# A change to a kernel

A Trainium2 kernel in raw Bass. Each change is traced through the code before it is run; then its result is given, and at the end why.

## The inputs

From the reference program:

~~~python
kernel_name = 'mk_macaron_d2_jaxref_r8_d034b1'
~~~

The reference program's inputs, by name, type and shape:

~~~text
L0_attn_x: float32 [8, 256, 128]
L0_attn_Wqkv: float32 [384, 128]
L0_attn_Wproj: float32 [128, 128]
L0_attn_bproj: float32 [128]
L0_ffn_norm_g: float32 [128]
L0_ffn_norm_b: float32 [128]
L0_ffn_slot_g: float32 [128]
L0_ffn_slot_b: float32 [128]
L0_ffn_scale: float32 [1]
L0_ffn_slot_embeds: float32 [16, 64, 128]
L0_ffn_Wg: float32 [16, 128, 256]
L0_ffn_bg: float32 [16, 256]
L0_ffn_Wu: float32 [16, 128, 256]
L0_ffn_bu: float32 [16, 256]
L0_ffn_Wd: float32 [16, 256, 128]
L0_ffn_bd: float32 [16, 128]
L1_attn_Wq: float32 [128, 128]
L1_attn_Wk: float32 [128, 128]
L1_attn_Wv: float32 [128, 128]
L1_attn_Wo: float32 [128, 128]
L1_attn_bo: float32 [128]
L1_attn_proj: float32 [16, 32, 8]
L1_ffn_w1_w: float32 [512, 128]
L1_ffn_w1_s: float32 [512]
L1_ffn_w2_w: float32 [512, 128]
L1_ffn_w2_s: float32 [512]
L1_ffn_h1_w: float32 [512, 512]
L1_ffn_h1_s: float32 [512]
L1_ffn_h2_w: float32 [512, 512]
L1_ffn_h2_s: float32 [512]
L1_ffn_w3_w: float32 [128, 512]
L1_ffn_w3_s: float32 [128]
~~~

## The kernel

This version passes the check below. Parts that the changes do not touch are left out, as marked.

~~~python
from contextlib import ExitStack
import concourse.bass as bass
import concourse.mybir as mybir
import numpy as np
ALU = mybir.AluOpType
ACT = mybir.ActivationFunctionType
F32 = mybir.dt.float32
F32R = mybir.dt.float32r
AX_X = mybir.AxisListType.X
P = 128
BATCHES, SEQ, D = 8, 256, 128
TILES = BATCHES * SEQ // P
PER = SEQ // P
EXPERTS, SLOTS, FE = 16, 64, 256
NSLOT = EXPERTS * SLOTS
ST = NSLOT // P
# ... lines 17 to 25 left out
CHUNK = 512
CHUNKS = BATCHES * SEQ // CHUNK
LN_EPS = 1e-5
ATT_EPS = 1e-6
QK_SCALE = HD ** -0.5
LN_STEPS = {"m": 11, "a": 4}
MOE_TOTALS = dict(
    pool=BATCHES * LN_STEPS["m"], turned=BATCHES, kept=BATCHES, zthi=BATCHES, ztlo=BATCHES, rows=BATCHES * PER,
    copied=BATCHES * PER, maxn=BATCHES * PER, columns=BATCHES * 4, maxs=BATCHES * 4,
# ... lines 35 to 40 stand in the diff
    pool=BATCHES * LN_STEPS["a"], turned=BATCHES, zthi=CHUNKS, ztlo=CHUNKS, p1=CHUNKS * HK, p2=CHUNKS * HK,
    silu=CHUNKS * HK, mixed=CHUNKS * HK, mixhi=CHUNKS * HK, prod=2 * CHUNKS * HK, gelu=2 * CHUNKS * HK,
    gelhi=2 * CHUNKS * HK, lo=3 * CHUNKS * HK, p3=CHUNKS, yt=CHUNKS, yp=CHUNKS, added=CHUNKS, mom=BATCHES * 4)
TOTALS = {"m0": MOE_TOTALS, "m1": MOE_TOTALS, "f0": FFN_TOTALS, "f1": FFN_TOTALS}
def as32(ap):
    return ap.bitcast(F32)
def build(nc, ins, out, stages=("m0", "la", "m1", "f0", "fa", "f1")):
    ffns = [st for st in stages if st in ("f0", "f1")]
    before = dict(zip(stages, ("init",) + tuple(stages[:-1])))
    with ExitStack() as ctx:
        def sb(name, shape, dtype=F32, scope=ctx):
            return scope.enter_context(nc.sbuf_tensor(name, shape, dtype))
        sems = {}
        def sem(name):
            stage, _, what = name.partition("_")
            if stage in TOTALS and what != "x":
                name = f"{stage[0]}_{what}"
            if name not in sems:
                sems[name] = ctx.enter_context(nc.semaphore(name))
            return sems[name]
# ... lines 61 to 64 left out
        def plain(eng, value):
            if isinstance(value, int):
# ... lines 67 to 70 left out
        def reached(name, value, eng=None):
            value = value + earlier(name)
            return sem(name), value if eng is None else plain(eng, value)
        def due(value):
            return not isinstance(value, int) or value > 0
# ... lines 76 to 95 left out
        featmask = sb("featmask", [P, VA])
        wqkv = sb("wqkv", [P, 3 * D])
        wproj = sb("wproj", [P, D])
        fw = sb("fw", [P, 4, D])
        proj_bd = sb("proj_bd", [P, HF])
        ffn_s = sb("ffn_s", [P, 4, HK])
        w3_s = sb("w3_s", [P, 2])
# ... lines 103 to 117 stand in the diff
        lnz_s = sb("lnz_s", [P, 2, ST], F32, moe2)
        shift_s = sb("shift_s", [P, 2, ST], F32, moe2)
        shift_hi = sb("shift_hi", [P, 2, ST], F32R, moe2)
# ... lines 121 to 127 stand in the diff
        se_stat = sb("se_stat", [P, ST, 8], F32, moe2)
        se_r = sb("se_r", [P, 2, ST], F32, moe2)
        moe3 = ExitStack()
        comb = sb("comb", [P, BATCHES, ST, SEQ], F32, moe3)
        moe3.close()
        la = ExitStack()
# ... lines 134 to 139 left out
        la.close()
        moe2.close()
        moe.close()
        l1 = ExitStack()
        ffw = sb("ffw", [P, 2 * HID + 2 * HK * HID + HK * D], F32, l1)
        pad = sb("pad", [P, 4 * NSLOT + 8 * SEQ - ffw.shape[1]], F32, l1)
# ... lines 146 to 150 left out
        ffn = ExitStack()
        fz_hi = sb("fz_hi", [P, 2, CHUNK], F32R, ffn)
        fz_lo = sb("fz_lo", [P, 2, CHUNK], F32R, ffn)
        even_hi = sb("even_hi", [P, 2, HK, CHUNK], F32R, ffn)
        even_lo = sb("even_lo", [P, 2, HK, CHUNK], F32R, ffn)
        odd_hi = sb("odd_hi", [P, 2, HK, CHUNK], F32R, ffn)
        odd_lo = sb("odd_lo", [P, 2, HK, CHUNK], F32R, ffn)
        whole = sb("whole", [P, HK, CHUNK], F32, ffn)
# ... lines 159 to 176 left out
        ps = ctx.enter_context(nc.psum_tensor("ps", [P, 8, 512], F32))
# ... lines 178 to 189 left out
        def store_slots(copy, j, p, k):
            for h in range(2):
                col = (h ^ p) * 512 + h * SLOTS
                dst = expert_io[:, 1 + 4 * k:5 + 4 * k, :]
                dst = dst[:, :, j * P + col:j * P + col + SLOTS] if isinstance(j, int) else dst[:, :, bass.ds(j * P + col, SLOTS)]
                last = copy(dst, ps[:, 6 + k, :].rearrange("p (t h s) -> p t h s", t=4, h=2)[:, :, h, :])
            return last
        @block.sync
        def _(sp):
            sp.dma_start(ident[:], ins["ident"]).then_inc(sem("ld_const"), 16)
            sp.dma_start(affine[:], ins["affine"].partition_broadcast(P)).then_inc(sem("ld_affine"), 16)
            for h in range(2):
                sp.dma_start(x[:, h * 8:h * 8 + 8, :],
                             ins["x"].rearrange("(t p) d -> p t d", p=P)[:, h * 8:h * 8 + 8, :]).then_inc(sem(f"ld_x{h}"), 16)
            sp.dma_start(logits[:, 1, 0, :].rearrange("p (t d) -> p t d", t=ST),
                         ins["slot_embeds"].rearrange("(t p) d -> p t d", p=P)).then_inc(sem("ld_se"), 16)
            sp.dma_start(cols[:, 0:3], ins["cols"]).then_inc(sem("ld_se"), 16)
            sp.dma_start(bgu[:].rearrange("p a b c -> p (a b c)"), ins["bgu"]).then_inc(sem("ld_w"), 16)
            sp.dma_start(bd_bc[:], ins["bd"].partition_broadcast(P)).then_inc(sem("ld_w"), 16)
            for dst, name in ((wqkv, "wqkv"), (wproj, "wproj"), (headmask, "headmask"), (featmask, "featmask"),
                              (proj_bd, "proj_bd"), (w3_s[:, 0:1], "w3_s")):
                sp.dma_start(dst[:] if dst is not w3_s else dst, ins[name]).then_inc(sem("ld_w"), 16)
            sp.dma_start(bproj_bc[:], ins["bproj"].partition_broadcast(P)).then_inc(sem("ld_w"), 16)
            sp.dma_start(bo_bc[:], ins["bo"].partition_broadcast(P)).then_inc(sem("ld_w"), 16)
            sp.dma_start(fw[:].rearrange("p a d -> p (a d)"), ins["fw"]).then_inc(sem("ld_w"), 16)
            sp.dma_start(ffn_s[:].rearrange("p a k -> p (a k)"), ins["ffn_s"]).then_inc(sem("ld_w"), 16)
            for st in stages:
# ... lines 217 to 234 stand in the diff
            for c in range(CHUNKS):
                sp.wait_ge(sem(f"{last}_x"), 2 * c + 2)
                sp.dma_start(view[:, 4 * c:4 * c + 4, :], x[:, 4 * c:4 * c + 4, :]).then_inc(sem("stored"), 16)
            sp.wait_ge(sem("stored"), 16 * CHUNKS)
        @block.gpsimd
        def _(pool):
# ... lines 241 to 243 left out
            def slot_scale():
                pool.wait_ge(sem("se_moments"), ST)
                go = Steps("se_scale")
                pool.tensor_scalar(se_r[:, 0, :], se_stat[:, :, 7], LN_EPS, None, ALU.add).then_inc(go.sem, go.step())
                pool.wait_ge(go.sem, go.n)
                pool.tensor_tensor(se_r[:, 1, :], se_r[:, 0, :], half_power[:, 0:ST], ALU.pow).then_inc(go.sem, go.step())
            def norm(st, b, p):
# ... lines 251 to 256 left out
                pool.tensor_tensor(r[:, 0:2], var, eps2[:], ALU.add).then_inc(go.sem, go.step())
# ... lines 258 to 261 left out
                if moe_ln:
                    pool.tensor_tensor(r[:, 4:6], scale, scale, ALU.mult).then_inc(go.sem, go.step())
                    pool.wait_ge(go.sem, plain(pool, go.n))
                    pool.tensor_tensor(r[:, 0:2], r[:, 4:6], var, ALU.mult).then_inc(go.sem, go.step())
                    pool.wait_ge(go.sem, plain(pool, go.n))
                    pool.tensor_scalar(r[:, 4:6], r[:, 0:2], LN_EPS, None, ALU.add).then_inc(go.sem, go.step())
# ... lines 268 to 270 left out
                    pool.tensor_tensor(r[:, 6:8], r[:, 0:2], scale, ALU.mult).then_inc(go.sem, go.step())
# ... lines 272 to 277 left out
                pool.tensor_tensor(z_in[:, p], x[:, batch(b), :],
                                          moments[:, batch(b), 0:1].broadcast_to([P, PER, D]), ALU.subtract).then_inc(go.sem, go.step())
                pool.wait_ge(go.sem, plain(pool, go.n))
                pool.tensor_tensor(z_in[:, p], z_in[:, p], scale.unsqueeze(2).broadcast_to([P, PER, D]), ALU.mult).then_inc(go.sem, go.step())
                if moe_ln:
                    pool.wait_ge(go.sem, plain(pool, go.n))
                    pool.tensor_tensor(z_in[:, p], z_in[:, p],
                                              affine[:, 0:1, :].broadcast_to([P, PER, D]), ALU.mult).then_inc(go.sem, go.step())
                    pool.wait_ge(go.sem, plain(pool, go.n))
                    pool.tensor_tensor(z_in[:, p], z_in[:, p],
                                              affine[:, 1:2, :].broadcast_to([P, PER, D]), ALU.add).then_inc(go.sem, go.step())
            def moe_pool(st):
                def keep(b, p):
                    if due(b - 1):
# ... lines 292 to 294 left out
                def slot_shifts(b, p):
                    if due(b - 1):
# ... lines 297 to 299 left out
                    pool.tensor_tensor(shift_s[:, p], negmax_s[:, p, :], lnz_s[:, p, :], ALU.subtract).then_inc(go.sem, go.step())
# ... lines 301 to 303 left out
                    pool.tensor_tensor(shift_lo[:, p], shift_s[:, p], as32(shift_hi[:, p]), ALU.subtract).then_inc(go.sem, go.step())
# ... lines 305 to 311 left out
                def step(b, j, p, ahead=True):
                    if ahead:
                        norm(st, b + 2, p)
                    if ahead or isinstance(b, int) and b < BATCHES - 1:
                        slot_shifts(b + 1, 1 - p)
                    if ahead:
                        keep(b + 2, p)
                step(0, 0, 0)
# ... lines 320 to 325 stand in the diff
                    moe_pool(st)
                elif st in ("f0", "f1"):
                    for b in range(BATCHES):
                        if b == 4 and st == ffns[0]:
                            if before[st] != "init":
                                pool.wait_ge(sem(f"{before[st]}_x"), BATCHES)
                            pool.wait_ge(sem("ld_ffw"), 16)
                            for n, part in enumerate((slice(H1, H2), slice(H2, ffw.shape[1]))):
                                pool.tensor_scalar(ffw_hi[:, part], ffw[:, part], 1.0, None, ALU.mult).then_inc(sem("deep_w"), 1)
                                pool.wait_ge(sem("deep_w"), 2 * n + 1)
                                pool.tensor_tensor(ffw_lo[:, part], ffw[:, part], as32(ffw_hi[:, part]), ALU.subtract).then_inc(sem("deep_w"), 1)
# ... lines 337 to 340 left out
        def _(pe):
            def turn(dst, src):
                return pe.transpose(dst, src, ident[:])
            def three(dst, a_hi, a_lo, b_hi, b_lo, start, stop):
                pe.matmul(dst, a_hi, b_lo, start=start, stop=False, skip_group_check=True)
                pe.matmul(dst, a_lo, b_hi, start=False, stop=False, skip_group_check=True)
                return pe.matmul(dst, a_hi, b_hi, start=False, stop=stop, skip_group_check=True)
# ... lines 348 to 353 left out
            def moe_tensor(st):
# ... lines 355 to 359 left out
                def rows(b, p):
                    pe.wait_ge(*reached(f"{st}_zthi", b + 1))
                    pe.wait_ge(*reached(f"{st}_ztlo", b + 1))
                    for i in range(PER):
                        if i == 1:
                            if due(b - 1):
                                pe.wait_ge(*reached(f"{st}_slots_a", b - 1))
                            if due(b - 1):
                                pe.wait_ge(*reached(f"{st}_slots_b", b - 1))
# ... lines 369 to 409 left out
                if st == "m0":
                    for t in range(ST):
                        pe.wait_ge(sem("se_norm"), t + 1)
                        turn(ps[:, t // 4, t % 4 * P:t % 4 * P + P], logits[:, 1, 0, t * D:t * D + D]).then_inc(sem("se_turned"), 1)
                    pe.wait_ge(sem("se_ready"), 2)
                    pe.wait_ge(sem("dve_const"), 1)
                rows(0, 0)
# ... lines 417 to 422 left out
                def step(b, j, p, ahead=True, last=False):
                    if not last:
                        rows(b + 1, 1 - p)
# ... lines 426 to 431 left out
                    if ahead:
                        tokens(b + 2, p)
                    if not last:
                        shift(b + 1, 1 - p)
                step(0, 0, 0)
                looped(pe, step, 1, BATCHES - 3)
                step(BATCHES - 3, 2, 1)
# ... lines 439 to 464 stand in the diff
                pe.wait_ge(*reached(f"{st}_slots_b", BATCHES))
                def pair(t):
                    up(t * 2 + 1, t, 1)
                    down(t * 2, t, 0)
                    up(t * 2 + 2, t + 1, 0)
                    down(t * 2 + 1, t, 1)
                up(0, 0, 0)
                pair(0)
                with pe.Fori(1, ST - 1) as t:
                    pair(t)
                up(EXPERTS - 1, ST - 1, 1)
                down(EXPERTS - 2, ST - 1, 0)
                down(EXPERTS - 1, ST - 1, 1)
                def combine(b, j, p):
                    pe.wait_ge(*reached(f"{st}_staged_a", b + 1))
                    pe.wait_ge(*reached(f"{st}_staged_b", b + 1))
                    if due(b - 1):
                        pe.wait_ge(*reached(f"{st}_x", b - 1))
                    for i in range(PER):
                        for t in range(ST):
                            w = logits[:, p].rearrange("p i (t n) -> p (i t) n", t=ST // PER)
                            mm = pe.matmul(ps[:, 2 * p + i, 0:OW - 1], w[:, t, i * P:i * P + P],
                                           expert_io[:, t, b * OW:b * OW + OW - 1] if isinstance(b, int) else
                                           expert_io[:, t, bass.ds(b * OW, OW - 1)],
                                           start=t == 0, stop=t == ST - 1)
                        mm.then_inc(sem(f"{st}_combined"), 1)
                pe.wait_ge(*reached(f"{st}_eo", EXPERTS * 2))
                pe.wait_ge(*reached(f"{st}_sums", ST))
                pe.wait_ge(*reached(f"{st}_gelu", EXPERTS * 2))
# ... lines 494 to 549 left out
            def ffn_tensor(st):
# ... lines 551 to 555 left out
                def gated(c, q, os):
# ... lines 557 to 559 left out
                    for o in os:
                        r = o % 2
                        for which in range(2):
# ... lines 563 to 565 left out
                            elif n >= 2:
                                pe.wait_ge(*reached(f"{st}_silu" if which == 0 else f"{st}_mixed", n - 1))
                            w = slice(which * HID + o * P, which * HID + o * P + P)
                            three(ps[:, 2 * r + which, :], ffw_hi[:, w], ffw_lo[:, w], fz_hi[:, q, :], fz_lo[:, q, :], True, True)\
                                .then_inc(sem(f"{st}_p1" if which == 0 else f"{st}_p2"), 1)
# ... lines 571 to 575 left out
                def hidden(j, layer, q):
                    pe.wait_ge(*reached(f"{st}_lo", ((j * 3 + layer - 1) * 2 + q) * HK + HK))
                    hi, lo = ((even_hi, even_lo), (odd_hi, odd_lo))[layer - 1]
                    for o in range(HK):
                        if layer == 1 and q == 0 and j > 0:
                            pe.wait_ge(*reached(f"{st}_yt", 2 * j))
                            pe.wait_ge(*reached(f"{st}_added", 2 * j))
                        elif layer == 1 and q == 0:
                            pe.wait_ge(*reached(f"{st}_ztlo", 2))
                        elif layer == 1:
                            pe.wait_ge(*reached(f"{st}_mixed", (j * 2 + 2) * HK))
                        else:
                            pe.wait_ge(*reached(f"{st}_gelu", (j * 4 + q) * HK + o + 1))
                        deep(ps[:, (4, 0)[q] + o, :], (W12, H1)[layer - 1], HID, o, hi[:, q], lo[:, q]).then_inc(sem(f"{st}_prod"), 1)
# ... lines 590 to 712 left out
        def _(act):
            def moe_scalar(st):
                def tokens(b, p):
                    act.wait_ge(*reached(f"{st}_turned", b + 1))
                    act.copy(zt_hi[:, p, :], ps[:, 4, 0:SEQ]).then_inc(sem(f"{st}_zthi"), 1)
# ... lines 718 to 724 left out
                def sums(b, p, ks):
                    for k in ks:
# ... lines 727 to 729 left out
                        for h in range(2):
                            t = 2 * k + h
                            last = act.activation(junk[:, 2 * (k % 2) + h, :], ps[:, k, h * SEQ:h * SEQ + SEQ], ACT.Exp,
                                                  bias=negmax_s[:, p, t:t + 1], accum_out=zsum_s[:, p, t:t + 1])
# ... lines 734 to 737 left out
                def dispatch(b, p):
                    for i in range(PER):
                        act.wait_ge(*reached(f"{st}_sub", b * 2 + (i + 1)))
                        act.activation(logits[:, p, i, :], logits[:, p, i, :], ACT.Exp).then_inc(sem(f"{st}_disp"), 1)
                def weights(b, p):
                    for k in range(4):
                        act.wait_ge(*reached(f"{st}_shifted", b * 4 + (k + 1)))
                        dst = comb[:, b, 2 * k:2 * k + 2, :] if isinstance(b, int) else comb[:, bass.ds(b, 1), 2 * k:2 * k + 2, :].rearrange("p a t n -> p (a t) n")
                        act.activation(dst, ps[:, k, :].rearrange("p (t n) -> p t n", t=2), ACT.Exp).then_inc(sem(f"{st}_comb"), 1)
                def slots_out(b, j, p):
                    act.wait_ge(*reached(f"{st}_slots", b + 1))
                    store_slots(act.copy, j, p, 0).then_inc(sem(f"{st}_slots_a"), 1)
# ... lines 750 to 758 left out
                def step(b, j, p, ahead=True, last=False):
# ... lines 760 to 765 left out
                    slots_out(b, j, p)
                    if ahead:
                        tokens(b + 2, p)
                    if not last:
                        weights(b + 1, 1 - p)
                step(0, 0, 0)
                looped(act, step, 1, BATCHES - 3)
# ... lines 773 to 778 stand in the diff
                        if due((e - 1) * 2 + (f + 1)):
# ... lines 780 to 791 stand in the diff
                    src = comb[:, b, 0:ST // 2, :] if isinstance(b, int) else comb[:, bass.ds(b, 1), 0:ST // 2, :].rearrange("p a t n -> p (a t) n")
                    act.copy(logits[:, p, 0, :].rearrange("p (t n) -> p t n", t=ST // 2), src).then_inc(sem(f"{st}_staged_a"), 1)
                all_batches(act, stage)
            def linear_attention_scalar(st):
                def first(b, p):
                    B = 4 * p
                    act.wait_ge(*reached(f"{st}_turned", b + 1))
                    act.copy(la_zt[:, p, :], ps[:, B + 2, 0:SEQ]).then_inc(sem(f"{st}_zt"), 1)
                    act.wait_ge(*reached(f"{st}_vp", b + 1))
                    act.copy(la_v[:, p, :, 0:D], ps[:, B + 1, 0:SEQ].rearrange("p (i d) -> p i d", i=PER)).then_inc(sem(f"{st}_v"), 1)
                    act.wait_ge(*reached(f"{st}_min", b + 1))
                    act.activation(la_min[:, p, :], la_min[:, p, :], ACT.Exp).then_inc(sem(f"{st}_exp"), 1)
                act.wait_ge(*reached(f"{st}_vones", 1))
                all_batches(act, lambda b, j, p: first(b, p))
            def ffn_scalar(st):
                def tokens(c, q):
                    act.wait_ge(*reached(f"{st}_turned", 2 * c + 2))
                    act.copy(fz_hi[:, q, :], ps[:, 6 + q, :]).then_inc(sem(f"{st}_zthi"), 1)
# ... lines 810 to 819 left out
                def high(n):
                    c, o = n // HK, n % HK
                    act.wait_ge(*reached(f"{st}_mixed", n + 1))
                    act.copy(even_hi[:, c % 2, o, :], whole[:, o, :]).then_inc(sem(f"{st}_mixhi"), 1)
                def gelus(j, layer, q):
                    for o in range(HK):
                        n = (j * 4 + (layer - 1) * 2 + q) * HK + o
                        act.wait_ge(*reached(f"{st}_prod", n + 1))
                        act.wait_ge(*reached(f"{st}_lo", ((j * 3 + layer) * 2 + q - 1) * HK + o + 1))
                        act.activation(whole[:, o, :], ps[:, (4, 0)[q] + o, :], ACT.Gelu, scale=ffn_s[:, 1 + layer, o:o + 1])\
                            .then_inc(sem(f"{st}_gelu"), 1)
# ... lines 831 to 835 left out
                if st == ffns[0]:
                    act.wait_ge(sem("ld_ffw"), 16)
                    for part in (slice(0, W12), slice(W12, H1)):
                        act.copy(ffw_hi[:, part], ffw[:, part]).then_inc(sem("first_w_hi"), 1)
# ... lines 840 to 855 left out
            def favor_scalar(st):
                def tokens(b, p):
                    act.wait_ge(*reached(f"{st}_turned", b + 1))
                    act.copy(fa_zt[:, p, :], ps[:, 1, 0:SEQ]).then_inc(sem(f"{st}_zt"), 1)
# ... lines 860 to 870 left out
                def turned(b, p):
                    for i in range(PER):
                        act.wait_ge(*reached(f"{st}_phitp", b * 2 + (i + 1)))
                        act.copy(fa_phit[:, p, i].rearrange("p g n -> p (g n)"), ps[:, i, :]).then_inc(sem(f"{st}_phit"), 1)
                def outputs(b, p):
                    act.wait_ge(*reached(f"{st}_otp", b + 1))
                    act.copy(fa_ot[:, p, :], ps[:, 0, 0:SEQ]).then_inc(sem(f"{st}_ot"), 1)
# ... lines 878 to 907 left out
        def _(dve):
            def after(st, b):
# ... lines 910 to 912 left out
                for i in range(PER):
                    src = x[:, b * PER + i, :] if isinstance(b, int) else x[:, bass.ds(b * PER + i, 1), :].rearrange("p a d -> p (a d)")
                    dve.bn_stats(bn6[:, i, :], src).then_inc(go.sem, go.step())
# ... lines 916 to 925 left out
            def moe_vector(st):
# ... lines 927 to 941 left out
                def subtract(b, p):
                    dve.wait_ge(*reached(f"{st}_spread", b + 1))
                    for i in range(PER):
                        dve.tensor_tensor(logits[:, p, i, :], logits[:, p, i, :],
                                          ps[:, 4:6, :].rearrange("p h n -> p (h n)"), ALU.add).then_inc(sem(f"{st}_sub"), 1)
                def slots_out(b, j, p):
                    dve.wait_ge(*reached(f"{st}_slots", b + 1))
                    store_slots(dve.tensor_copy, j, p, 1).then_inc(sem(f"{st}_slots_b"), 1)
                def swapped_slots():
# ... lines 951 to 955 left out
                    for h in range(2):
                        dve.tensor_tensor(swapped[1][:, :, 1 - h, :], pairs[:, :, h, :],
                                          as32(swapped[0][:, :, 1 - h, :]), ALU.subtract).then_inc(sem("se_ready"), 1)
# ... lines 959 to 968 left out
                def step(b, j, p, ahead=True, last=False):
                    if not last:
                        max_n(b + 1, 1 - p, 0)
                    subtract(b, p)
# ... lines 973 to 976 left out
                    if ahead:
                        tokens(b + 2, p)
                step(0, 0, 0)
                looped(dve, step, 1, BATCHES - 3)
                step(BATCHES - 3, 2, 1)
                step(BATCHES - 2, 3, 0, False)
                step(BATCHES - 1, 3, 1, False, True)
                def mix(e, p):
# ... lines 985 to 995 stand in the diff
                        rows = slice(half * 64, half * 64 + 64)
                        block_t = expert_io[rows, t, :] if isinstance(t, int) else expert_io[rows, bass.ds(t, 1), :].rearrange("p a n -> p (a n)")
                        dst = block_t.rearrange("p (j q o) -> p q j o", q=2, o=OW)[:, half ^ p, :, 0:D]
                        bias = bd_bc[rows, e:e + 1, :] if isinstance(e, int) else bd_bc[rows, bass.ds(e, 1), :]
                        dve.tensor_tensor(dst, ps[rows, 4 + p, :].rearrange("p (j o) -> p j o", o=D),
                                          bias.broadcast_to([64, BATCHES // 2, D]), ALU.add).then_inc(sem(f"{st}_eo"), 1)
                dve.wait_ge(sem("dve_two"), 1)
                def sum_columns(t):
                    block_t = expert_io[:, t, :] if isinstance(t, int) else expert_io[:, bass.ds(t, 1), :].rearrange("p a n -> p (a n)")
# ... lines 1005 to 1007 left out
                with dve.Fori(0, ST - 1) as t:
# ... lines 1009 to 1013 left out
                mix(EXPERTS - 1, 1)
                outputs(EXPERTS - 2, ST - 1, 0)
                outputs(EXPERTS - 1, ST - 1, 1)
                sum_columns(ST - 1)
                def stage(b, j, p):
                    if due((b - 1) * 2):
                        dve.wait_ge(*reached(f"{st}_combined", (b - 1) * 2))
                    src = comb[:, b, ST // 2:ST, :] if isinstance(b, int) else comb[:, bass.ds(b, 1), ST // 2:ST, :].rearrange("p a t n -> p (a t) n")
                    dve.tensor_copy(logits[:, p, 1, :].rearrange("p (t n) -> p t n", t=ST // 2), src).then_inc(sem(f"{st}_staged_b"), 1)
                def residual(b, j, p):
# ... lines 1024 to 1028 left out
                    for i in range(PER):
                        tile = b * PER + i
                        xt = x[:, tile, :] if isinstance(b, int) else x[:, bass.ds(tile, 1), :].rearrange("p a d -> p (a d)")
                        dve.scalar_tensor_tensor(xt, ps[:, 2 * p + i, 0:D], zcol[:, p, i:i + 1], xt, ALU.mult, ALU.add).then_inc(go.sem, go.step())
# ... lines 1033 to 1040 left out
            def linear_attention_vector(st):
# ... lines 1042 to 1048 left out
                def sums(b, p):
                    B = 4 * p
                    dve.wait_ge(*reached(f"{st}_kvp", b + 1))
                    dve.tensor_tensor(la_kv[:, p, 0, :], ps[:, B + 1, SEQ:SEQ + D], headmask[:], ALU.mult).then_inc(sem(f"{st}_kv"), 1)
                    dve.tensor_scalar(la_kv[:, p, 1, :], headmask[:], ps[:, B + 1, SEQ + D:SEQ + D + 1], None, ALU.mult)\
                        .then_inc(sem(f"{st}_kv"), 1)
                def divide(b, p):
# ... lines 1056 to 1058 left out
                    dve.tensor_scalar(den, ps[:, 4 * p + 3, SEQ:2 * SEQ], ATT_EPS, None, ALU.add).then_inc(go.sem, go.step())
# ... lines 1060 to 1062 left out
                    dve.tensor_tensor(la_o[:, p, 0, :], ps[:, 4 * p + 3, 0:SEQ], den, ALU.mult).then_inc(go.sem, go.step())
                def residual(b, p):
# ... lines 1065 to 1067 left out
                    dve.tensor_tensor(tmp, ps[:, 4 * p + 2, SEQ:2 * SEQ].rearrange("p (i d) -> p i d", i=PER),
                                      bproj_bc[:].unsqueeze(1).broadcast_to([P, PER, D]), ALU.add).then_inc(go.sem, go.step())
                    dve.wait_ge(go.sem, go.n)
                    xb = x[:, batch(b), :]
                    dve.tensor_tensor(xb, xb, tmp, ALU.add).then_inc(go.sem, go.step())
# ... lines 1073 to 1089 left out
            def ffn_vector(st):
                def tokens(c, q):
                    dve.wait_ge(*reached(f"{st}_zthi", c + 1))
                    dve.tensor_tensor(fz_lo[:, q, :], ps[:, 6 + q, :], as32(fz_hi[:, q, :]), ALU.subtract).then_inc(sem(f"{st}_ztlo"), 1)
                def low(hi, lo, o):
                    dve.tensor_tensor(lo[:, o, :], whole[:, o, :], as32(hi[:, o, :]), ALU.subtract).then_inc(sem(f"{st}_lo"), 1)
                def mixes(c, q, os):
                    for o in os:
# ... lines 1098 to 1103 left out
                        dve.scalar_tensor_tensor(whole[:, o, :], ps[:, 2 * (o % 2) + 1, :], ffn_s[:, 1, o:o + 1], silu_out[:, o % 2, :],
                                                 ALU.mult, ALU.mult).then_inc(sem(f"{st}_mixed"), 1)
# ... lines 1106 to 1127 left out
                if st == ffns[0]:
                    for n, part in enumerate((slice(0, W12), slice(W12, H1))):
                        dve.wait_ge(sem("first_w_hi"), n + 1)
                        dve.tensor_tensor(ffw_lo[:, part], ffw[:, part], as32(ffw_hi[:, part]), ALU.subtract).then_inc(sem("first_w_lo"), 1)
# ... lines 1132 to 1152 left out
            def favor_vector(st):
# ... lines 1154 to 1160 left out
                def shifts(b, p):
# ... lines 1162 to 1165 left out
                    dve.tensor_tensor(cc[:, 1, :], ps[:, 3, NORMS:NORMS + 4 * HEADS], cc[:, 0, :], ALU.add).then_inc(go.sem, go.step())
                def subtract(b, p, n):
                    dve.wait_ge(*reached(f"{st}_maxs", b * 5 + 5))
                    for a in (2 - 2 * n, 3 - 2 * n):
                        dve.tensor_tensor(fa_phi[:, p, a, :].rearrange("p (h m) -> p h m", m=FEAT),
                                          ps[:, 4 + a, :].rearrange("p (h m) -> p h m", m=FEAT),
                                          fa_c[:, p, 1, a * HEADS:a * HEADS + HEADS].unsqueeze(2).broadcast_to([P, HEADS, FEAT]),
                                          ALU.subtract).then_inc(sem(f"{st}_sub"), 1)
                def guards(b, p):
                    for n in range(2):
                        dve.wait_ge(*reached(f"{st}_exp", b * 2 + (n + 1)))
                        phi = fa_phi[:, p, 2 - 2 * n:4 - 2 * n].rearrange("p a f -> p (a f)")
                        dve.tensor_scalar(phi, phi, ATT_EPS, None, ALU.add).then_inc(sem(f"{st}_phi"), 1)
                def sums(b, p):
                    dve.wait_ge(*reached(f"{st}_kvp", b + 1))
                    dve.tensor_tensor(fa_kv[:, p], ps[:, 3, SEQ:SEQ + FG * VA].rearrange("p (g v) -> p g v", g=FG),
                                      featmask[:].unsqueeze(1).broadcast_to([P, FG, VA]), ALU.mult).then_inc(sem(f"{st}_kv"), 1)
                def divide(b, p):
# ... lines 1184 to 1187 left out
                    dve.tensor_scalar(den, num[:, :, :, VA - 4:VA], ATT_EPS * FEAT, None, ALU.add).then_inc(go.sem, go.step())
# ... lines 1189 to 1196 left out
                def residual(b, p):
                    dve.wait_ge(*reached(f"{st}_yp", b + 1))
                    dve.tensor_tensor(fa_y[:, p], ps[:, 0, SEQ:2 * SEQ].rearrange("p (i d) -> p i d", i=PER),
                                      bo_bc[:].unsqueeze(1).broadcast_to([P, PER, D]), ALU.add).then_inc(sem(f"{st}_yout"), 1)
# ... lines 1201 to 1203 left out
                    dve.tensor_tensor(xb, xb, fa_y[:, p], ALU.add).then_inc(go.sem, go.step())
# ... lines 1205 to 1230 left out
            if "m0" in stages:
                dve.wait_ge(sem("ld_se"), 32)
                go = Steps("se_steps")
                for k in range(2):
                    dve.tensor_tensor(cols[:, 3 + k:4 + k], cols[:, k:k + 1], cols[:, 2:3], ALU.mult).then_inc(go.sem, go.step())
                for t in range(ST):
                    dve.bn_stats(se_stat[:, t, 0:6], logits[:, 1, 0, t * D:t * D + D]).then_inc(go.sem, go.step())
# ... lines 1238 to 1241 left out
            if "m0" in stages:
                dve.wait_ge(sem("se_scale"), 2)
                dve.wait_ge(sem("se_moments"), ST)
                for t in range(ST):
                    row = logits[:, 1, 0, t * D:t * D + D]
                    dve.tensor_scalar(row, row, se_stat[:, t, 6:7], se_r[:, 1, t:t + 1], ALU.subtract, ALU.mult).then_inc(sem("se_norm"), 1)
                flat = logits[:, 0, 0, :]
                for k in range(2):
                    dve.wait_ge(sem("se_turned"), 4 * k + 4)
                    dve.tensor_scalar(flat[:, k * 512:k * 512 + 512], ps[:, k, :], cols[:, 3:4], cols[:, 4:5], ALU.mult, ALU.add).then_inc(go.sem, go.step())
# ... lines 1252 to 1254 left out
                dve.tensor_tensor(se_lo[:, 0, :], flat, as32(se_hi[:, 0, :]), ALU.subtract).then_inc(sem("se_ready"), 1)
            if stages[0] != "m0":
                moments_of((4, 5, 6, 7))
            for st in stages:
# ... lines 1259 to 1262 left out
                if st == "f0":
                    dve.tensor_scalar(w3_s[:, 1:2], w3_s[:, 0:1], 0.5, None, ALU.mult).then_inc(sem("w3_half"), 1)
                {"m": moe_vector, "l": linear_attention_vector, "f": ffn_vector}[st[0]](st) if st != "fa" else favor_vector(st)
def arrange(a):
    f = np.float32
    t = lambda m: np.ascontiguousarray(np.transpose(m))
    rows = lambda m, k: np.ascontiguousarray(m.reshape(k, P, -1).transpose(1, 0, 2).reshape(P, -1))
# ... lines 1270 to 1310 left out
~~~

## The check

Each version is built for the chip and then run in the instruction-level simulator with its race detector on. The run must end, and the outputs must be finite and agree with the reference within bounds. A version can fail by a data race, a semaphore race, a deadlock, NaN or inf, wrong values, a read of memory that it has not written, or a refusal by the build. The simulator fills memory that was never written with NaN and refuses most reads of bytes that still belong to an earlier tile.

## Change 1, to the kernel above

~~~diff
--- before.py
+++ after.py
@@ -35,6 +35,7 @@
     zs=BATCHES * 4, lnz=BATCHES, shift=BATCHES * 3, spread=BATCHES, sub=BATCHES * PER,
     disp=BATCHES * PER, shifted=BATCHES * 4, comb=BATCHES * 4, slots=BATCHES, slots_a=BATCHES, slots_b=BATCHES,
     wgu0=EXPERTS // 2 * 16, wgu1=EXPERTS // 2 * 16, wd0=EXPERTS // 2 * 16, wd1=EXPERTS // 2 * 16, gate=EXPERTS * 2, up=EXPERTS * 2, gelu=EXPERTS * 2, h=EXPERTS * 2,
+    guhi=EXPERTS * 2, gulo=EXPERTS * 2, dhi=EXPERTS, dlo=EXPERTS, hhi=EXPERTS * 2, hlo=EXPERTS * 2,
     down=EXPERTS, eo=EXPERTS * 2, sums=ST, staged_a=BATCHES, staged_b=BATCHES, combined=BATCHES * PER,
     steps=BATCHES * 4, mom=BATCHES * 4)
 FFN_TOTALS = dict(
@@ -103,15 +104,25 @@
         moe = ExitStack()
         se_hi = sb("se_hi", [P, 2, NSLOT], F32R, moe)
         se_lo = sb("se_lo", [P, 2, NSLOT], F32R, moe)
-        zt_hi = sb("zt_hi", [P, 2, SEQ], F32R, moe)
-        zt_lo = sb("zt_lo", [P, 2, SEQ], F32R, moe)
-        junk = sb("junk", [P, 4, SEQ], F32, moe)
+        first_phase = ExitStack()
+        zt_hi = sb("zt_hi", [P, 2, SEQ], F32R, first_phase)
+        zt_lo = sb("zt_lo", [P, 2, SEQ], F32R, first_phase)
+        junk = sb("junk", [P, 4, SEQ], F32, first_phase)
+        first_phase.close()
+        es_hi = sb("es_hi", [P, 2, CHUNK], F32R, moe)
+        es_lo = sb("es_lo", [P, 2, CHUNK], F32R, moe)
         moe2 = ExitStack()
         expert_io = sb("expert_io", [P, ST + 1, BATCHES * OW], F32, moe2)
         bd_bc = sb("bd_bc", [P, EXPERTS, D], F32, moe2)
         wx = sb("wx", [P, 2, 3 * FE], F32, moe2)
         bgu = sb("bgu", [P, 2, EXPERTS, 2], F32, moe2)
-        logits = sb("logits", [P, 2, PER, NSLOT], F32, moe2)
+        others = ExitStack()
+        logits = sb("logits", [P, 2, PER, NSLOT], F32, others)
+        others.close()
+        hm_hi = sb("hm_hi", [P, 2, 2, CHUNK], F32R, moe2)
+        hm_lo = sb("hm_lo", [P, 2, 2, CHUNK], F32R, moe2)
+        wx_hi = sb("wx_hi", [P, 2, 3 * FE], F32R, moe2)
+        wx_lo = sb("wx_lo", [P, 2, 3 * FE], F32R, moe2)
         negmax_n = sb("negmax_n", [P, 2, PER], F32R, moe2)
         negmax_s = sb("negmax_s", [P, 2, ST], F32, moe2)
         zsum_s = sb("zsum_s", [P, 2, ST], F32, moe2)
@@ -121,7 +132,7 @@
         shift_lo = sb("shift_lo", [P, 2, ST], F32R, moe2)
         z_slots = sb("z_slots", [P, 2, PER, D], F32, moe2)
         gate = sb("gate", [P, 2, CHUNK], F32, moe2)
-        hmid = sb("hmid", [P, 2, 2, CHUNK], F32, moe2)
+        hmid = sb("hmid", [P, 2, CHUNK], F32, moe2)
         affine = sb("affine", [P, 2, D], F32, moe2)
         cols = sb("cols", [P, 6], F32, moe2)
         zcol = sb("zcol", [P, 2, PER], F32, moe2)
@@ -217,18 +228,18 @@
                 if st[0] == "m":
                     for p in range(2):
                         if st == "m1":
-                            sp.wait_ge(*reached("m0_down", EXPERTS))
+                            sp.wait_ge(*reached("m0_dlo", EXPERTS))
                         sp.dma_start(wx[:, p, 0:2 * FE], ins["wx"][p, :, 0:2 * FE]).then_inc(sem(f"{st}_wgu{p}"), 16)
                         sp.dma_start(wx[:, p, 2 * FE:], ins["wx"][p, :, 2 * FE:]).then_inc(sem(f"{st}_wd{p}"), 16)
                     with sp.Fori(0, EXPERTS // 2 - 1) as t:
                         for p in range(2):
-                            sp.wait_ge(*reached(f"{st}_up", t * 4 + (2 * p + 2)))
+                            sp.wait_ge(*reached(f"{st}_gulo", t * 4 + (2 * p + 2)))
                             sp.dma_start(wx[:, p, 0:2 * FE], ins["wx"][t * 2 + (p + 2), :, 0:2 * FE]).then_inc(sem(f"{st}_wgu{p}"), 16)
-                            sp.wait_ge(*reached(f"{st}_down", t * 2 + (p + 1)))
+                            sp.wait_ge(*reached(f"{st}_dlo", t * 2 + (p + 1)))
                             sp.dma_start(wx[:, p, 2 * FE:], ins["wx"][t * 2 + (p + 2), :, 2 * FE:]).then_inc(sem(f"{st}_wd{p}"), 16)
                 if st == "f0":
                     if "m1" in stages:
-                        sp.wait_ge(*reached("m1_slots", BATCHES))
+                        sp.wait_ge(*reached("m1_down", EXPERTS))
                     sp.dma_start(ffw[:], ins["ffw"]).then_inc(sem("ld_ffw"), 16)
             last = stages[-1]
             view = out.rearrange("(t p) d -> p t d", p=P)
@@ -320,6 +331,21 @@
                 looped(pool, step, 1, BATCHES - 3)
                 step(BATCHES - 3, 2, 1)
                 step(BATCHES - 2, 3, 0, False)
+                def low_halves(e, t, p):
+                    src = expert_io[:, t + 1, p * CHUNK:p * CHUNK + CHUNK] if isinstance(t, int) else \
+                        expert_io[:, bass.ds(t + 1, 1), p * CHUNK:p * CHUNK + CHUNK].rearrange("p a n -> p (a n)")
+                    gu, down = slice(0, 2 * FE), slice(2 * FE, 3 * FE)
+                    pool.wait_ge(*reached(f"{st}_guhi", e * 2 + 1, pool))
+                    pool.tensor_tensor(wx_lo[:, p, gu], wx[:, p, gu], as32(wx_hi[:, p, gu]), ALU.subtract).then_inc(sem(f"{st}_gulo"), 1)
+                    pool.wait_ge(*reached(f"{st}_guhi", e * 2 + 2, pool))
+                    pool.tensor_tensor(es_lo[:, p, :], src, as32(es_hi[:, p, :]), ALU.subtract).then_inc(sem(f"{st}_gulo"), 1)
+                    pool.wait_ge(*reached(f"{st}_dhi", e + 1, pool))
+                    pool.tensor_tensor(wx_lo[:, p, down], wx[:, p, down], as32(wx_hi[:, p, down]), ALU.subtract).then_inc(sem(f"{st}_dlo"), 1)
+                low_halves(0, 0, 0)
+                low_halves(1, 0, 1)
+                with pool.Fori(1, ST) as t:
+                    low_halves(t * 2, t, 0)
+                    low_halves(t * 2 + 1, t, 1)
             for st in stages:
                 if st[0] == "m":
                     pool.wait_ge(sem("ld_affine"), 16)
@@ -439,26 +465,25 @@
                 step(BATCHES - 2, 3, 0, False)
                 step(BATCHES - 1, 3, 1, False, True)
                 def up(e, t, p):
-                    pe.wait_ge(*reached(f"{st}_wgu{p}", (t + 1) * 16))
-                    for f in range(2):
-                        for which in range(2):
+                    pe.wait_ge(*reached(f"{st}_gulo", e * 2 + 2))
+                    for which in range(2):
+                        for f in range(2):
                             if due((e - 1) * 2 + (f + 1)):
                                 pe.wait_ge(*reached(f"{st}_gelu" if which == 0 else f"{st}_h", (e - 1) * 2 + (f + 1)))
-                            w0 = which * FE + f * P
-                            mm = pe.matmul(ps[:, 2 * which + f, :], wx[:, p, w0:w0 + P],
-                                           expert_io[:, t + 1, p * 512:p * 512 + 512] if isinstance(t, int) else
-                                           expert_io[:, bass.ds(t + 1, 1), p * 512:p * 512 + 512].rearrange("p a n -> p (a n)"),
-                                           start=True, stop=True)
-                            mm.then_inc(sem(f"{st}_gate" if which == 0 else f"{st}_up"), 1)
+                            w = slice(which * FE + f * P, which * FE + f * P + P)
+                            three(ps[:, 2 * which + f, :], wx_hi[:, p, w], wx_lo[:, p, w], es_hi[:, p, :], es_lo[:, p, :], True, True)\
+                                .then_inc(sem(f"{st}_gate" if which == 0 else f"{st}_up"), 1)
                 def down(e, t, p):
-                    pe.wait_ge(*reached(f"{st}_wd{p}", (t + 1) * 16))
-                    pe.wait_ge(*reached(f"{st}_h", e * 2 + 2))
+                    pe.wait_ge(*reached(f"{st}_dlo", e + 1))
+                    pe.wait_ge(*reached(f"{st}_hlo", e * 2 + 2))
                     if due((e - 1) * 2):
                         pe.wait_ge(*reached(f"{st}_eo", (e - 1) * 2))
                     for jj in range(BATCHES // 2):
+                        rows = slice(jj * P, jj * P + P)
                         for f in range(2):
-                            mm = pe.matmul(ps[:, 4 + p, jj * P:jj * P + P], hmid[:, p, f, jj * P:jj * P + P],
-                                           wx[:, p, 2 * FE + f * D:2 * FE + f * D + D], start=f == 0, stop=f == 1)
+                            w = slice(2 * FE + f * D, 2 * FE + f * D + D)
+                            mm = three(ps[:, 4 + p, rows], hm_hi[:, p, f, rows], hm_lo[:, p, f, rows],
+                                       wx_hi[:, p, w], wx_lo[:, p, w], f == 0, f == 1)
                     mm.then_inc(sem(f"{st}_down"), 1)
                 pe.wait_ge(*reached(f"{st}_comb", BATCHES * 4))
                 pe.wait_ge(*reached(f"{st}_slots_a", BATCHES))
@@ -773,6 +798,19 @@
                 step(BATCHES - 3, 2, 1)
                 step(BATCHES - 2, 3, 0, False)
                 step(BATCHES - 1, 3, 1, False, True)
+                def slots_of(e, t, p):
+                    act.wait_ge(*reached(f"{st}_wgu{p}", (t + 1) * 16))
+                    if due(e * 2 - 2):
+                        act.wait_ge(*reached(f"{st}_up", e * 2 - 2))
+                    act.copy(wx_hi[:, p, 0:2 * FE], wx[:, p, 0:2 * FE]).then_inc(sem(f"{st}_guhi"), 1)
+                    src = expert_io[:, t + 1, p * CHUNK:p * CHUNK + CHUNK] if isinstance(t, int) else \
+                        expert_io[:, bass.ds(t + 1, 1), p * CHUNK:p * CHUNK + CHUNK].rearrange("p a n -> p (a n)")
+                    act.copy(es_hi[:, p, :], src).then_inc(sem(f"{st}_guhi"), 1)
+                def down_of(e, t, p):
+                    act.wait_ge(*reached(f"{st}_wd{p}", (t + 1) * 16))
+                    if due(e - 1):
+                        act.wait_ge(*reached(f"{st}_down", e - 1))
+                    act.copy(wx_hi[:, p, 2 * FE:], wx[:, p, 2 * FE:]).then_inc(sem(f"{st}_dhi"), 1)
                 def gelus(e, p):
                     for f in range(2):
                         act.wait_ge(*reached(f"{st}_gate", e * 2 + (f + 1)))
@@ -780,12 +818,32 @@
                             act.wait_ge(*reached(f"{st}_h", (e - 1) * 2 + (f + 1)))
                         bias = bgu[:, 0, e, f:f + 1] if isinstance(e, int) else bgu[:, 0, bass.ds(e, 1), f]
                         act.activation(gate[:, f, :], ps[:, f, :], ACT.Gelu, bias=bias).then_inc(sem(f"{st}_gelu"), 1)
+                def hidden(e, p):
+                    for f in range(2):
+                        act.wait_ge(*reached(f"{st}_h", e * 2 + (f + 1)))
+                        if f == 0 and due(e - 1):
+                            act.wait_ge(*reached(f"{st}_down", e - 1))
+                        act.copy(hm_hi[:, p, f, :], hmid[:, f, :]).then_inc(sem(f"{st}_hhi"), 1)
+                def expert(e, t, p, ahead=True):
+                    gelus(e, p)
+                    if ahead:
+                        slots_of(e + 2, t + 1, p)
+                    hidden(e, p)
+                    if ahead:
+                        down_of(e + 2, t + 1, p)
                 act.wait_ge(sem("ld_w"), 16 * 12)
-                gelus(0, 0)
-                with act.Fori(0, ST - 1) as t:
-                    gelus(t * 2 + 1, 1)
-                    gelus(t * 2 + 2, 0)
-                gelus(EXPERTS - 1, 1)
+                act.wait_ge(*reached(f"{st}_slots_b", BATCHES))
+                act.wait_ge(*reached(f"{st}_slots_a", BATCHES))
+                for e in range(2):
+                    slots_of(e, 0, e)
+                    down_of(e, 0, e)
+                expert(0, 0, 0)
+                expert(1, 0, 1)
+                with act.Fori(1, ST - 1) as t:
+                    expert(t * 2, t, 0)
+                    expert(t * 2 + 1, t, 1)
+                expert(EXPERTS - 2, ST - 1, 0, False)
+                expert(EXPERTS - 1, ST - 1, 1, False)
                 def stage(b, j, p):
                     if due((b - 1) * 2):
                         act.wait_ge(*reached(f"{st}_combined", (b - 1) * 2))
@@ -985,11 +1043,15 @@
                     for f in range(2):
                         dve.wait_ge(*reached(f"{st}_gelu", e * 2 + (f + 1)))
                         dve.wait_ge(*reached(f"{st}_up", e * 2 + (f + 1)))
-                        if due(e - 1):
-                            dve.wait_ge(*reached(f"{st}_down", e - 1))
+                        if due(e * 2):
+                            dve.wait_ge(*reached(f"{st}_hlo", e * 2))
                         bias = bgu[:, 1, e, f:f + 1] if isinstance(e, int) else bgu[:, 1, bass.ds(e, 1), f]
-                        dve.scalar_tensor_tensor(hmid[:, p, f, :], ps[:, 2 + f, :], bias, gate[:, f, :], ALU.add, ALU.mult)\
+                        dve.scalar_tensor_tensor(hmid[:, f, :], ps[:, 2 + f, :], bias, gate[:, f, :], ALU.add, ALU.mult)\
                             .then_inc(sem(f"{st}_h"), 1)
+                    for f in range(2):
+                        dve.wait_ge(*reached(f"{st}_hhi", e * 2 + (f + 1)))
+                        dve.tensor_tensor(hm_lo[:, p, f, :], hmid[:, f, :], as32(hm_hi[:, p, f, :]), ALU.subtract)\
+                            .then_inc(sem(f"{st}_hlo"), 1)
                 def outputs(e, t, p):
                     dve.wait_ge(*reached(f"{st}_down", e + 1))
                     for half in range(2):
~~~

### Trace

1. Hunks in order.
 - Totals: guhi, gulo, hhi, hlo at 32, and dhi, dlo at 16.
 - Layout: zt_hi, zt_lo and junk sit in a closed `first_phase`, with es_hi and es_lo after it. logits sits in a closed `others`, with hm_hi, hm_lo, wx_hi and wx_lo after it. hmid shrinks to [P, 2, CHUNK].
 - SP: the wx refills wait on gulo and dlo, and ffw waits on `m1_down`.
 - Pool: `low_halves` is added for 16 experts.
 - PE: `up` and `down` use `three` on split operands, in banks 0-3 and 4+p.
 - ACT: adds `slots_of`, `down_of`, `hidden` and `expert`.
 - DVE: `mix` writes hmid[f], then hm_lo.

2. Bytes of the first overlay. zt_hi 2048, zt_lo 2048 and junk 4096 make 8192. es_hi 4096 and es_lo 4096 also make 8192. `pad` is sized so that `ffw` and `pad` together cover 4 * NSLOT + 8 * SEQ floats = 24576 bytes, which equals se_hi + se_lo + 8192. So the later regions keep their starts. es_hi lies on zt_hi and zt_lo, and es_lo lies on junk.

3. Bytes of the second overlay. logits [2, 2, 1024] is 16384 per partition. hm_hi is 2*2*512*4 = 8192, and so is hm_lo. With the stack released by `others.close()`, logits[:, 0, 0] covers hm_hi[:, 0] and logits[:, 0, 1] covers hm_hi[:, 1]. logits[:, 1, 0] covers hm_lo[:, 0] and logits[:, 1, 1] covers hm_lo[:, 1]. wx_hi and wx_lo extend 12288 beyond, and hmid gives back 4096, so growth is 8192. The printed buffers come to roughly 200000 bytes against 208 KiB, but lines 76-95 are unseen, so no full total can be formed.

4. Is es_hi written too early? `slots_of(0, 0, 0)` follows waits for slots_b and slots_a at BATCHES. These come after every `slots` increment of PE, whose earlier matmuls finish in program order. ACT's own junk writes precede guhi, and Pool waits on guhi before writing es_lo. The same waits put the phase-one logits readers on PE before the first hm write. The entry side of both overlays is ordered.

5. Ring of two for wx_hi and es_hi. For e=2, ACT waits up >= 2, which means both ups of expert 0 are done. For e=15 it waits up >= 28, so expert 13 is done. `down_of(2)` waits down >= 1, so expert 0 is done. Pool's low writes follow guhi and dhi, so they inherit these waits. SP at t=0, p=0 waits gulo 2 and dlo 1, meaning that Pool, and ACT before it, have finished reading wx slot 0. Those reuses hold.

6. expert_io: `outputs(e, t)` writes block t, whose slots fed experts 2t-2 and 2t-1. Pool's es_lo read of those gives gulo, then up, then down, which `outputs` awaits. That is ordered.

7. hmid and hm ring. `mix(1)` waits hlo >= 2, which follows hhi 2, so ACT has read hmid of expert 0. `hidden(2)` waits down >= 1, so PE has left slot 0. DVE writes hm_lo only after hhi of the same expert, so it inherits that wait.

8. Could it deadlock? Middle trip e=4: ACT does gelus(4), then waits up 10, which PE's up(4) gives from gelu 8 and h 8. `hidden(4)` needs h from DVE, which needs gelu and up of 4. `down_of(6)` waits down 5. PE does up(5), needing gulo 12 (copied earlier), gelu 10 and h 10, then down(4), needing hlo 10 and eo 6. DVE's outputs(3) comes before mix(5), and outputs(2) earlier still, so eo 6 arrives. No cycle.

9. `three` in `down`: for each jj, f=0 starts and f=1 adds. The groups of one bank run one after the other, so a later start clears only bits of finished columns. The PSUM page of the Trainium skill says only bits are cleared and data stays. This is right.

10. The exit side of the logits overlay. After `expert(EXPERTS - 1, ST - 1, 1, False)`, ACT goes to `all_batches(act, stage)`. For b=0, `due((b - 1) * 2)` is false, so nothing is awaited before `act.copy(logits[:, p, 0, :]...)`, which writes hm_hi[:, 0]. For b=1, (1-1)*2 = 0 asks for no new `combined` count either, and it writes logits[:, 1, 0], which is hm_lo[:, 0]. Who last reads those? PE's `down(EXPERTS - 2, ST - 1, 0)` does, with p=0.

11. Does any earlier ACT wait imply down(14)? `hidden(15)` waits down >= 14, which covers experts 0 to 13 only; expert 14 is count 15. It also waits h 31 and 32. Those come from DVE's mix(15), which needs gelu, up 32 and hlo 30. PE order is up(15), down(14), down(15), so up 32 comes before down(14). DVE takes outputs(14) and outputs(15) only after mix(15). Before it, outputs(13) requires just down 14. So no chain reaches down 15.

12. What may overlap: once up(15) finishes, PE issues down(14), which is 2*2*3 = 12 matmuls on hm_hi[:, 0] and hm_lo[:, 0], held also by eo 26. Meanwhile gelu, DVE's h and two ACT copies run, followed by the stage copy. Nothing orders the stage write against those reads, whichever ends first in time. Before the change stage wrote logits while PE read a separate hmid, so no wait was needed.

13. DVE's `stage` writes logits[:, p, 1], the p=1 halves of hm_hi and hm_lo. It comes after outputs(15), which waited down 16. That side closes.

14. ffw load: `m1_down` at 16 covers PE reads of es_hi and es_lo, and Pool's accesses before them. Next-stage zt_hi writes wait on turned, which PE raises after its downs. Both are fine.

15. Weighing: the counts, the rings and the progress of the queues hold, and space is the lesser doubt. The fault met is ACT's first two stage copies over hm_hi[:, 0] and hm_lo[:, 0] with no wait for down(14). Timing might keep the values correct, but the accesses stay unordered, so the forecast is that the race detector reports a data race in m0.

Verdict before the run: it fails with a data race (chance of passing: 10 in 100).

### Result

The version failed with a data race.

~~~text
RaceCondition: Single-core race (core 0)
WRITE(logits) without proper synchronization with prior op READ(hm_hi) which is PE instruction #1067, but this WRITE is only synchronized with PE instructions through #1064.
Prior Instruction I-2274 :  PE Matmult out=[dt.float32@ps_set+2048:[[4096, 128], [1, 128]]] in=[dt.float32r@wx_hi_set+512:[[1536, 128], [1, 128]], dt.float32r@hm_hi_set:[[2048, 128], [1, 128]]] start_tensor_calc=False stop_tensor_calc=False tile_size=(128, 128) tile_position=(0, 0) 
Current Instruction I-6045 : ACT TensorCopy out=[dt.float32@logits_set:[[4096, 128], [1, 1024]]] in=[dt.float32@comb_set:[[16384, 128], [1, 1024]]]  update:S[m_staged_a]++1
~~~

## Trying a fix

Steps 10 to 12 found this fault. PE #1067, on bank 4 with `hm_hi` offset 0 and `wx_hi` offset 512, is `down(14)`'s high-by-high matmul; ACT I-6045 is `stage(0)`'s copy. Coverage through #1064 stops at `up(15)`. ACT needs a `down` wait.

~~~diff
--- before.py
+++ after.py
@@ -845,4 +845,5 @@
                 expert(EXPERTS - 2, ST - 1, 0, False)
                 expert(EXPERTS - 1, ST - 1, 1, False)
+                act.wait_ge(*reached(f"{st}_down", EXPERTS))
                 def stage(b, j, p):
                     if due((b - 1) * 2):
~~~

All hm readers on PE end before ACT's first stage copy, in m0 and m1 alike. No cycle arises: `down(15)` needs hlo 32, which follows ACT's hhi 32, already raised, and eo 28, which DVE raises before `mix(15)`. No total or buffer changes. The remaining risk is a fault behind this one, in la, m1 or f0, where left-out lines place the later buffers over the shifted regions. Chance of passing: 83 in 100.

The patched version passed the check.

The run confirms that the wait closes the reported race in the simulator, and that no other fault shows; the patched version was not run on a chip. The patch cures the fault and keeps the whole change, with one count more order than needed: `EXPERTS - 1` covers the p=0 halves that batches 0 and 1 overwrite, if the left-out `all_batches` passes p as b % 2; that count was not run. Given up is their overlap with `down(15)`. The forecast's "before `mix(15)`" rests on left-out loop lines.

## Why change 1 failed

When two buffers share bytes, the next writer of one must be ordered after the last reader of the other, through a semaphore if they sit on different engines. The race message shows this, and the Trainium skill's architecture page calls unsynchronised access to one memory a real hazard. Before the change `hmid` was separate, which protected the same `stage` lines. A chip is exposed too: an early copy would corrupt the hidden values.

The trace in hindsight. The forecast before the failing run was right. Steps 10 and 11 decided it: the wait skipped at b=0 and without effect at b=1, and `down` reaching ACT only at 14.

Step 12 is false in "2*2*3 = 12 matmuls": `for jj in range(BATCHES // 2)` makes 4 trips, so there are 4*2*3 = 24. The conclusion stands.

Step 3's "roughly 200000 bytes" cannot be recounted, since it needs `OW`, whose value is not printed; the patched version, with the same buffers, shows that they fit. Step 8's order of `outputs` and `mix` rests on left-out loop lines. Its finding of no cycle, and the rings of steps 5 to 7, are settled for the simulator by the pass of the patched version, which differs only by one wait.

To carry over. When a change lays a new buffer over an old one's bytes, check both ends of the overlay on every engine: each buffer's first writes must be ordered, for example by a wait of their own or through a chain of waits, after the last reads and writes of the buffer that held the bytes before. Look above all at first iterations whose waits are skipped.
